# First version of a fused cross-attention and mixture-of-experts layer: five hand-synchronised engine programs, with the FFN of one batch item run alongside the attention of the next

A Trainium2 kernel in raw Bass, reviewed for correctness before it was run.

## The reference

~~~python
import numpy as np
import jax
import jax.numpy as jnp
def _softmax(x, axis=-1):
    return jax.nn.softmax(x, axis=axis)
def _gelu(x):
    return jax.nn.gelu(x, approximate=True)
def _silu(x):
    return jax.nn.silu(x)
def _sigmoid(x):
    return jax.nn.sigmoid(x)
def _layernorm(x, axis=-1, eps=1e-05):
    m = jnp.mean(x, axis=axis, keepdims=True)
    v = jnp.var(x, axis=axis, keepdims=True)
    return (x - m) / jnp.sqrt(v + eps)
def _scatter_add(tgt, idx, src, axis=0):
    return tgt.at[idx].add(src)
def _segment_sum(src, seg, n):
    return jax.ops.segment_sum(src, seg, n)
kernel_name = 'mk_xattn_ffn_d1_seqx_r8_a19e84'
def setup_inputs(seed: int=0):
    np.random.seed(seed)
    _w = jnp.asarray
    def _rec_inputs():
        import jax
        import jax.numpy as jnp
        _rk = jax.random.key(seed)
        x = -0.0002928 + 1 * jax.random.normal(jax.random.fold_in(_rk, 1), (4, 512, 128), jnp.float32)
        _lenS = 512 - jax.random.randint(jax.random.fold_in(_rk, 7), (4,), 0, max(1, 512 // 4) + 1, jnp.int32)
        _lenS2 = 32 - jax.random.randint(jax.random.fold_in(_rk, 8), (4,), 0, max(1, 32 // 4) + 1, jnp.int32)
        _ctx_1024P = jax.random.normal(jax.random.fold_in(_rk, 11), (4, 16, 128), jnp.float32)
        _ctx_1024c = jax.random.dirichlet(jax.random.fold_in(_rk, 511), 0.3 * jnp.ones((16,), jnp.float32), (4, 32))
        _ctx_1024t = jnp.einsum('bsk,bkd->bsd', _ctx_1024c, _ctx_1024P)
        _ctx_1024t = _ctx_1024t * jax.lax.rsqrt(jnp.mean(jnp.square(_ctx_1024t)) + 1e-12) * 0.953939
        ctx_1024 = -1.39393e-06 + 0.999914 * (_ctx_1024t + 0.3 * jax.random.normal(jax.random.fold_in(_rk, 611), (4, 32, 128), jnp.float32))
        _validS = jnp.arange(512)[None, :] < _lenS[:, None]
        _validS2 = jnp.arange(32)[None, :] < _lenS2[:, None]
        _causal = jnp.tril(jnp.ones((512, 512), dtype=bool))
        mask_Bx1xSxS2_ff0 = jnp.where(jnp.ones((4, 1, 512, 32), dtype=bool), 0.0, -1000000000.0).astype(jnp.float32)
        return (x, ctx_1024, mask_Bx1xSxS2_ff0)
    x, ctx_1024, mask_Bx1xSxS2_ff0 = _rec_inputs()
    def _L0_xattn_setup():
        import jax, jax.numpy as jnp
        import numpy as np
        B, S, D, H = (2, 256, 128, 16)
        HD = D // H
        def _split_heads(x):
            b, s, _ = x.shape
            return x.reshape(b, s, H, HD).transpose(0, 2, 1, 3)
        key = jax.random.key(seed)
        ks = jax.random.split(key, 12)
        init = lambda k, shape: jax.random.normal(k, shape, dtype=jnp.float32) * (1.0 / np.sqrt(shape[0]))
        return {'q': jax.random.normal(ks[0], (B, S, D), dtype=jnp.float32), 'k': jax.random.normal(ks[1], (B, S, D), dtype=jnp.float32), 'v': jax.random.normal(ks[2], (B, S, D), dtype=jnp.float32), 'mask': jnp.zeros((B, 1, S, S), dtype=jnp.float32), 'Wq': init(ks[3], (D, D)), 'bq': jnp.zeros((D,), jnp.float32), 'Wk': init(ks[4], (D, D)), 'bk': jnp.zeros((D,), jnp.float32), 'Wv': init(ks[5], (D, D)), 'bv': jnp.zeros((D,), jnp.float32), 'Wo': init(ks[6], (D, D)), 'bo': jnp.zeros((D,), jnp.float32)}
    _L0_xattn_all = _L0_xattn_setup()
    _L0_xattn_in = {k: v for k, v in _L0_xattn_all.items() if k in ('Wq', 'bq', 'Wk', 'bk', 'Wv', 'bv', 'Wo', 'bo')}
    del _L0_xattn_all
    def _L0_ffn_setup():
        import jax, jax.numpy as jnp
        import numpy as np
        QMAX = 127.0
        def _quant_dequant(w):
            scale = jnp.max(jnp.abs(w), axis=-1, keepdims=True) / QMAX
            scale = jnp.maximum(scale, 1e-08)
            q = jnp.clip(jnp.round(w / scale), -QMAX, QMAX)
            return q * scale
        key = jax.random.key(seed)
        ks = jax.random.split(key, 7)
        B, S, D, F, E, NS = (2, 256, 128, 256, 8, 1)
        std = 1.0 / np.sqrt(D)
        x = jax.random.normal(ks[0], (B, S, D), dtype=jnp.float32)
        router_w = _quant_dequant(jax.random.normal(ks[1], (E, D), dtype=jnp.float32) * std)
        router_b = jnp.zeros((E,), dtype=jnp.float32)
        w_up = _quant_dequant(jax.random.normal(ks[2], (E, F, D), dtype=jnp.float32) * std)
        w_down = _quant_dequant(jax.random.normal(ks[3], (E, D, F), dtype=jnp.float32) / np.sqrt(F))
        shared_w_up = _quant_dequant(jax.random.normal(ks[4], (NS, F, D), dtype=jnp.float32) * std)
        shared_w_down = _quant_dequant(jax.random.normal(ks[5], (NS, D, F), dtype=jnp.float32) / np.sqrt(F))
        return {'x': x, 'router_w': router_w, 'router_b': router_b, 'w_up': w_up, 'w_down': w_down, 'shared_w_up': shared_w_up, 'shared_w_down': shared_w_down}
    _L0_ffn_all = _L0_ffn_setup()
    _L0_ffn_in = {k: v for k, v in _L0_ffn_all.items() if k in ('router_w', 'router_b', 'w_up', 'w_down', 'shared_w_up', 'shared_w_down')}
    del _L0_ffn_all
    return {'x': x, 'ctx_1024': ctx_1024, 'mask_Bx1xSxS2_ff0': mask_Bx1xSxS2_ff0, 'L0_xattn_Wq': _L0_xattn_in['Wq'], 'L0_xattn_bq': _L0_xattn_in['bq'], 'L0_xattn_Wk': _L0_xattn_in['Wk'], 'L0_xattn_bk': _L0_xattn_in['bk'], 'L0_xattn_Wv': _L0_xattn_in['Wv'], 'L0_xattn_bv': _L0_xattn_in['bv'], 'L0_xattn_Wo': _L0_xattn_in['Wo'], 'L0_xattn_bo': _L0_xattn_in['bo'], 'L0_ffn_router_w': _L0_ffn_in['router_w'], 'L0_ffn_router_b': _L0_ffn_in['router_b'], 'L0_ffn_w_up': _L0_ffn_in['w_up'], 'L0_ffn_w_down': _L0_ffn_in['w_down'], 'L0_ffn_shared_w_up': _L0_ffn_in['shared_w_up'], 'L0_ffn_shared_w_down': _L0_ffn_in['shared_w_down']}
def reference(x, ctx_1024, mask_Bx1xSxS2_ff0, L0_xattn_Wq, L0_xattn_bq, L0_xattn_Wk, L0_xattn_bk, L0_xattn_Wv, L0_xattn_bv, L0_xattn_Wo, L0_xattn_bo, L0_ffn_router_w, L0_ffn_router_b, L0_ffn_w_up, L0_ffn_w_down, L0_ffn_shared_w_up, L0_ffn_shared_w_down):
    import jax
    import jax.numpy as jnp
    def _L0_xattn_ref(q, k, v, mask, Wq, bq, Wk, bk, Wv, bv, Wo, bo):
        import jax, jax.numpy as jnp
        import numpy as np
        B, S, D, H = (2, 256, 128, 16)
        HD = D // H
        def _split_heads(x):
            b, s, _ = x.shape
            return x.reshape(b, s, H, HD).transpose(0, 2, 1, 3)
        qh = _split_heads(q @ Wq + bq)
        kh = _split_heads(k @ Wk + bk)
        vh = _split_heads(v @ Wv + bv)
        scores = jnp.einsum('bhqd,bhkd->bhqk', qh, kh) / jnp.sqrt(jnp.float32(D))
        scores = scores + mask * -1000000000.0
        attn = jax.nn.softmax(scores, axis=-1)
        out = jnp.einsum('bhqk,bhkd->bhqd', attn, vh)
        out = out.transpose(0, 2, 1, 3).reshape(q.shape[0], -1, D)
        return out @ Wo + bo
    def _L0_ffn_ref(x, router_w, router_b, w_up, w_down, shared_w_up, shared_w_down):
        import jax, jax.numpy as jnp
        import numpy as np
        QMAX = 127.0
        def _quant_dequant(w):
            scale = jnp.max(jnp.abs(w), axis=-1, keepdims=True) / QMAX
            scale = jnp.maximum(scale, 1e-08)
            q = jnp.clip(jnp.round(w / scale), -QMAX, QMAX)
            return q * scale
        B, S, D = x.shape
        E = router_w.shape[0]
        TOPK = 2
        xt = x.reshape(-1, D)
        logits = xt @ router_w.T + router_b
        probs = jax.nn.softmax(logits, axis=-1)
        top_vals, top_idx = jax.lax.top_k(probs, TOPK)
        top_vals = top_vals / jnp.sum(top_vals, axis=-1, keepdims=True)
        combine = jnp.sum(jax.nn.one_hot(top_idx, E, dtype=xt.dtype) * top_vals[..., None], axis=1)
        h = jnp.einsum('td,efd->tef', xt, w_up)
        y = jnp.einsum('tef,edf->ted', jax.nn.silu(h), w_down)
        out = jnp.einsum('ted,te->td', y, combine)
        hs = jnp.einsum('td,sfd->tsf', xt, shared_w_up)
        out = out + jnp.einsum('tsf,sdf->td', jax.nn.silu(hs), shared_w_down)
        return out.reshape(B, S, D)
    x = x + _L0_xattn_ref(_layernorm(x, axis=-1), ctx_1024, ctx_1024, mask_Bx1xSxS2_ff0, L0_xattn_Wq, L0_xattn_bq, L0_xattn_Wk, L0_xattn_bk, L0_xattn_Wv, L0_xattn_bv, L0_xattn_Wo, L0_xattn_bo)
    x = x + _L0_ffn_ref(_layernorm(x, axis=-1), L0_ffn_router_w, L0_ffn_router_b, L0_ffn_w_up, L0_ffn_w_down, L0_ffn_shared_w_up, L0_ffn_shared_w_down)
    return x
_drawn_inputs = setup_inputs
def setup_inputs(seed=0):
    import zlib
    import numpy as np
    out = dict(_drawn_inputs(seed))
    spreads = {'L0_xattn_bq': (0.0, 0.405),
     'L0_xattn_bk': (0.0, 0.8),
     'L0_xattn_bv': (0.0, 0.1),
     'L0_xattn_bo': (0.0, 0.1),
     'L0_ffn_router_b': (0.0, 0.1)}
    factors = {}
    for name, (base, spread) in spreads.items():
        noise = np.random.default_rng([zlib.crc32(name.encode()), seed]).standard_normal(out[name].shape)
        drawn = base * np.exp(spread * noise) if base else spread * noise
        out[name] = jnp.asarray(drawn.astype(out[name].dtype))
    for name, factor in factors.items():
        out[name] = (out[name] * factor).astype(out[name].dtype)
    return out
~~~

## The kernel

A first version; none has passed the check yet.

The kernel computes layernorm, 16-head cross-attention, a second layernorm, a top-2 router and eight experts plus a shared one, for four batch items. It overlaps the attention of item `w` with the FFN of item `w - 1` in an 18-step schedule that PE, ACT and DVE follow in the same order. Score, router and up-projection products use float32r high and low parts in three accumulating matmuls, to keep near-fp32 precision at lower cost. All eight PSUM banks are assigned by hand, and counting semaphores order every hand-over.

~~~python
from contextlib import ExitStack
import numpy as np
import concourse.bass as bass
from concourse import mybir
F32 = mybir.dt.float32
F32R = mybir.dt.float32r
BF16 = mybir.dt.bfloat16
U32 = mybir.dt.uint32
ALU = mybir.AluOpType
ACT = mybir.ActivationFunctionType
AX_X = mybir.AxisListType.X
P = 128
B, S, D = 4, 512, 128
CTX = 32
H, HD = 16, 8
GH = P // CTX
NG = H // GH
NT = S // P
E, F = 8, 256
NE = E + 1
FC = F // P
NU = NE * FC
TOPK = 2
PARTS = 3
SCALE = 1.0 / float(np.sqrt(np.float32(D)))
MASK_SCALE = -1000000000.0
LN_EPS = 1e-5
C_IDENT = 0
C_HEAD = C_IDENT + P
C_GROUP = C_HEAD + H
C_ONES = C_GROUP + GH
C_IOTA = C_ONES + CTX
C_PICK = C_IOTA + E
C_END = C_PICK + E * P
def shape_constants():
    c = np.zeros((P, C_END), np.float32)
    p = np.arange(P)
    c[:, C_IDENT:C_HEAD] = np.eye(P, dtype=np.float32)
    c[:, C_HEAD:C_GROUP] = p[:, None] // HD == np.arange(H)[None, :]
    c[:, C_GROUP:C_ONES] = p[:, None] // CTX == np.arange(GH)[None, :]
    c[:, C_ONES:C_IOTA] = p[:, None] // CTX == np.arange(CTX)[None, :] // HD
    c[:, C_IOTA:C_PICK] = np.arange(E)[None, :]
    rows = np.arange(PARTS * E)
    pick = rows[:, None] % E == np.arange(E)[None, :]
    c[: PARTS * E, C_PICK:] = np.repeat(pick, P, axis=1)
    return c
def xattn_moe(nc: bass.Bass, x, ctx_t, mask, wq, bq, wk, bk, wv, bv, wo, bo,
              router_t, router_b, w_up_t, w_down_t, consts, out):
    with ExitStack() as stack:
        def sb(name, shape, dt=F32):
            return stack.enter_context(nc.sbuf_tensor(name, shape, dt))
        def bank(name):
            return stack.enter_context(nc.psum_tensor(name, [P, S], F32))
        def sem(name):
            return stack.enter_context(nc.semaphore(name))
        cst = sb("cst", [P, C_END])
        ident = cst[:, C_IDENT:C_HEAD]
        pick = sb("pick", [PARTS * E, E * P], BF16)
        ident16 = sb("ident16", [P, P], BF16)
        xin = sb("xin", [P, B, NT, D])
        msk = sb("msk", [P, B, NT, CTX])
        ctxt = sb("ctxt", [D, B * CTX])
        ctxrep = sb("ctxrep", [D, B, GH, CTX])
        wq_s, wk_s, wv_s, wo_s = sb("wq_s", [D, D]), sb("wk_s", [D, D]), sb("wv_s", [D, D]), sb("wo_s", [D, D])
        bq_s, bk_s = sb("bq_s", [D, 1]), sb("bk_s", [D, 1])
        bv_s, bo_s, rb_s = sb("bv_s", [P, D]), sb("bo_s", [P, D]), sb("rb_s", [P, E])
        rt = sb("rt", [D, E])
        rt_hi, rt_lo = sb("rt_hi", [D, E], F32R), sb("rt_lo", [D, E], F32R)
        wup = sb("wup", [D, NE * F])
        wup_hi, wup_lo = sb("wup_hi", [D, NE * F], F32R), sb("wup_lo", [D, NE * F], F32R)
        wdn = sb("wdn", [P, NU, D])
        kt = sb("kt", [D, B * CTX])
        kblk = sb("kblk", [D, B, H, CTX])
        kblk_hi, kblk_lo = sb("kblk_hi", [D, B, H * CTX], F32R), sb("kblk_lo", [D, B, H * CTX], F32R)
        vrep = sb("vrep", [P, B, D])
        vblk = sb("vblk", [P, B, D])
        eps = sb("eps", [P, 2 * NT])
        stats = sb("stats", [P, NT, 6])
        mv = sb("mv", [P, 2, NT, 2])
        vareps = sb("vareps", [P, NT])
        rstd = sb("rstd", [P, 2, NT])
        xn = sb("xn", [P, NT, D])
        xnt = sb("xnt", [D, S])
        qt_hi, qt_lo = sb("qt_hi", [D, S], F32R), sb("qt_lo", [D, S], F32R)
        score = sb("score", [P, NT, H, CTX])
        rowmax = sb("rowmax", [P, NT, H])
        prob = sb("prob", [P, NT, H * CTX])
        probt = sb("probt", [P, NG, S])
        rsum = sb("rsum", [D, S])
        ot = sb("ot", [D, S])
        xb = sb("xb", [P, B, NT, D])
        x2 = sb("x2", [P, B, NT, D])
        xn2 = sb("xn2", [P, NT, D])
        x2t_hi, x2t_lo = sb("x2t_hi", [D, S], F32R), sb("x2t_lo", [D, S], F32R)
        logit = sb("logit", [P, NT, E])
        top = sb("top", [P, NT, 8])
        topi = sb("topi", [P, NT, 8], U32)
        lead = sb("lead", [P, NT])
        tanh = sb("tanh", [P, NT])
        topw = sb("topw", [P, NT, TOPK])
        hot = sb("hot", [P, TOPK, NT, E])
        comb = sb("comb", [P, NT, E])
        rest1, rest2 = sb("rest1", [P, NT, E]), sb("rest2", [P, NT, E])
        parts = sb("parts", [P, NT, PARTS, E], BF16)
        combt = sb("combt", [PARTS * E, S], BF16)
        silu = sb("silu", [P, 4, S])
        act_in = sb("act_in", [P, 4, S])
        yt = sb("yt", [D, S])
        res = sb("res", [P, B, NT, D])
        hid = [bank("hid0"), bank("hid1")]
        yacc = bank("yacc")
        cbc = bank("cbc")
        sc = bank("sc")
        tp = bank("tp")
        pv = bank("pv")
        mx = bank("mx")
        in_x = [sem(f"in_x{b}") for b in range(B)]
        in_ctx, in_cst, in_wq, in_kv, in_mask = sem("in_ctx"), sem("in_cst"), sem("in_wq"), sem("in_kv"), sem("in_mask")
        in_bias, in_wo, in_router, in_up, in_down = sem("in_bias"), sem("in_wo"), sem("in_router"), sem("in_up"), sem("in_down")
        out_stored = sem("out_stored")
        k_done, v_done = sem("k_done"), sem("v_done")
        xt_done, q_done, s_done, ptr_done, pv_done = sem("xt_done"), sem("q_done"), sem("s_done"), sem("ptr_done"), sem("pv_done")
        wo_done, x2t_done, logit_done, ct_done, cbc_done = sem("wo_done"), sem("x2t_done"), sem("logit_done"), sem("ct_done"), sem("cbc_done")
        up_done, down_done, outt_done = sem("up_done"), sem("down_done"), sem("outt_done")
        upw_hi, xnt_copied, qhi_ready, prob_ready, pt_copied = sem("upw_hi"), sem("xnt_copied"), sem("qhi_ready"), sem("prob_ready"), sem("pt_copied")
        x2hi_ready, tanh_ready, silu_ready, yt_ready = sem("x2hi_ready"), sem("tanh_ready"), sem("silu_ready"), sem("yt_ready")
        dve_step = sem("dve_step")
        kt_ready, kblk0_ready, vblk_ready, const_ready, upw_lo = sem("kt_ready"), sem("kblk0_ready"), sem("vblk_ready"), sem("const_ready"), sem("upw_lo")
        stats_ready, xn_ready, qlo_ready, max_ready, ot_ready = sem("stats_ready"), sem("xn_ready"), sem("qlo_ready"), sem("max_ready"), sem("ot_ready")
        score_evac = sem("score_evac")
        x2_ready, stats2_ready, xn2_ready, x2lo_ready = sem("x2_ready"), sem("stats2_ready"), sem("xn2_ready"), sem("x2lo_ready")
        logit_ready, lead_ready, parts_ready, combt_ready, scaled_ready = sem("logit_ready"), sem("lead_ready"), sem("parts_ready"), sem("combt_ready"), sem("scaled_ready")
        res_ready = sem("res_ready")
        pool_step = sem("pool_step")
        eps_ready, rstd_ready, rstd2_ready, shifted_ready, xb_ready, kblk_ready = sem("eps_ready"), sem("rstd_ready"), sem("rstd2_ready"), sem("shifted_ready"), sem("xb_ready"), sem("kblk_ready")
        def scaled_upto(n):
            return (n // NU) * (NU - FC) + n % NU - FC + 1
        block = stack.enter_context(nc.Block())
        @block.sync
        def _(sp):
            sp.dma_start(xin[:, 0], x[0].rearrange("(p j) d -> p j d", j=NT)).then_inc(in_x[0], 16)
            sp.dma_start(cst[:, :], consts).then_inc(in_cst, 16)
            sp.dma_start(wq_s[:, :], wq).then_inc(in_wq, 16)
            sp.dma_start(bq_s[:, :], bq.rearrange("(d a) -> d a", a=1)).then_inc(in_wq, 16)
            sp.dma_start(msk[:, :, :, :], mask.rearrange("b a (p j) k -> p (b a) j k", j=NT)).then_inc(in_mask, 16)
            sp.dma_start(wo_s[:, :], wo).then_inc(in_wo, 16)
            sp.dma_start(wup[:, :], w_up_t).then_inc(in_up, 16)
            sp.dma_start(wdn[:, :, :], w_down_t).then_inc(in_down, 16)
            for b in range(1, B):
                sp.dma_start(xin[:, b], x[b].rearrange("(p j) d -> p j d", j=NT)).then_inc(in_x[b], 16)
            for b in range(B):
                sp.wait_ge(res_ready, b + 1)
                sp.dma_start(out[b].rearrange("(p j) d -> p j d", j=NT), res[:, b]).then_inc(out_stored, 16)
            sp.wait_ge(out_stored, 16 * B)
        @block.gpsimd
        def _(pool):
            steps = [0]
            def own(ins):
                steps[0] += 1
                ins.then_inc(pool_step, 1)
                pool.wait_ge(pool_step, steps[0])
            def root(src, dst, done):
                own(nc.gpsimd.tensor_scalar(vareps[:, :], mv[:, src, :, 1], LN_EPS, None, ALU.add))
                nc.gpsimd.tensor_tensor(rstd[:, src, :], vareps[:, :], eps[:, 0:NT], ALU.pow).then_inc(done, 1)
            nc.gpsimd.memset(eps[:, :], -0.5).then_inc(eps_ready, 1)
            pool.wait_ge(eps_ready, 1)
            for w in range(B):
                pool.wait_ge(stats_ready, w + 1)
                root(0, 0, rstd_ready)
                if w == 0:
                    pool.wait_ge(in_bias, 16 * 3)
                pool.wait_ge(in_x[w], 16)
                nc.gpsimd.tensor_tensor(xb[:, w], xin[:, w], bo_s[:, :].unsqueeze(1).broadcast_to([P, NT, D]),
                                        ALU.add).then_inc(xb_ready, 1)
                if w + 1 < B:
                    pool.wait_ge(kt_ready, 1)
                    k_next = kt[:, (w + 1) * CTX:(w + 2) * CTX].unsqueeze(1).broadcast_to([D, H, CTX])
                    heads = cst[:, C_HEAD:C_GROUP].unsqueeze(2).broadcast_to([D, H, CTX])
                    own(nc.gpsimd.tensor_tensor(kblk[:, w + 1], k_next, heads, ALU.mult))
                    flat = kblk[:, w + 1].rearrange("p h k -> p (h k)")
                    own(nc.gpsimd.tensor_copy(kblk_hi[:, w + 1], flat))
                    nc.gpsimd.tensor_tensor(kblk_lo[:, w + 1], flat, kblk_hi[:, w + 1].bitcast(F32),
                                            ALU.subtract).then_inc(kblk_ready, 1)
                for j in range(NT):
                    pool.wait_ge(max_ready, NT * w + j + 1)
                    nc.gpsimd.tensor_tensor(score[:, j], score[:, j], rowmax[:, j].unsqueeze(2).broadcast_to([P, H, CTX]),
                                            ALU.subtract).then_inc(shifted_ready, 1)
                pool.wait_ge(stats2_ready, w + 1)
                root(1, 1, rstd2_ready)
        @block.scalar
        def _(act):
            act.dma_start(ctxt[:, :], ctx_t[:, :, 0, :]).then_inc(in_ctx, 16)
            act.dma_start(wk_s[:, :], wk).then_inc(in_kv, 16)
            act.dma_start(bk_s[:, :], bk.rearrange("(d a) -> d a", a=1)).then_inc(in_kv, 16)
            act.dma_start(wv_s[:, :], wv).then_inc(in_kv, 16)
            act.dma_start(ctxrep[:, :, :, :], ctx_t).then_inc(in_ctx, 16)
            act.dma_start(bv_s[:, :], bv.partition_broadcast(P)).then_inc(in_bias, 16)
            act.dma_start(bo_s[:, :], bo.partition_broadcast(P)).then_inc(in_bias, 16)
            act.dma_start(rb_s[:, :], router_b.partition_broadcast(P)).then_inc(in_bias, 16)
            act.dma_start(rt[:, :], router_t).then_inc(in_router, 16)
            def silu_chunk(n):
                act.wait_ge(up_done, n + 1)
                f = n % FC
                if n % NU < FC:
                    if n >= 4:
                        act.wait_ge(down_done, n - 3)
                    nc.scalar.activation(act_in[:, n % 4], hid[f][:, :], ACT.Silu).then_inc(silu_ready, 1)
                else:
                    if (n - 4) % NU >= FC and n >= 4:
                        act.wait_ge(scaled_ready, scaled_upto(n - 4))
                    nc.scalar.activation(silu[:, n % 4], hid[f][:, :], ACT.Silu).then_inc(silu_ready, 1)
            def attention(b, s):
                if s == 1:
                    act.wait_ge(xt_done, b + 1)
                    nc.scalar.activation(xnt[:, :], tp[:, :], ACT.Copy).then_inc(xnt_copied, 1)
                if s == 2:
                    act.wait_ge(q_done, b + 1)
                    nc.scalar.activation(qt_hi[:, :], mx[:, :], ACT.Identity, bias=bq_s[:, :]).then_inc(qhi_ready, 1)
                if s == 8:
                    act.wait_ge(shifted_ready, NT * (b + 1))
                    nc.scalar.activation(prob[:, :, :], score[:, :, :, :].rearrange("p j h k -> p j (h k)"),
                                         ACT.Exp).then_inc(prob_ready, 1)
                if 9 <= s < 9 + NT:
                    j = s - 9
                    act.wait_ge(ptr_done, NT * b + j + 1)
                    nc.scalar.activation(probt[:, :, j * P:(j + 1) * P], tp[:, :].rearrange("p (g t) -> p g t", g=NG),
                                         ACT.Copy).then_inc(pt_copied, 1)
                if s == 17:
                    act.wait_ge(x2t_done, b + 1)
                    nc.scalar.activation(x2t_hi[:, :], tp[:, :], ACT.Copy).then_inc(x2hi_ready, 1)
            act.wait_ge(in_up, 16)
            nc.scalar.activation(wup_hi[:, :], wup[:, :], ACT.Copy).then_inc(upw_hi, 1)
            for w in range(B + 1):
                f = w - 1
                if f >= 0:
                    for c in range(FC):
                        silu_chunk(NU * f + c)
                    act.wait_ge(lead_ready, w)
                    nc.scalar.activation(tanh[:, :], lead[:, :], ACT.Tanh, scale=0.5).then_inc(tanh_ready, 1)
                for s in range(NU):
                    if f >= 0 and s % 2 == 0 and s // 2 + 1 < NE:
                        for c in range(FC):
                            silu_chunk(NU * f + FC * (s // 2 + 1) + c)
                    if w < B:
                        attention(w, s)
                if f >= 0:
                    act.wait_ge(down_done, NU * w)
                    nc.scalar.activation(yt[:, :], yacc[:, :], ACT.Copy).then_inc(yt_ready, 1)
        @block.vector
        def _(dve):
            steps = [0]
            def own(ins):
                steps[0] += 1
                ins.then_inc(dve_step, 1)
                dve.wait_ge(dve_step, steps[0])
            def layernorm_stats(src, which, done):
                for j in range(NT):
                    last = nc.vector.bn_stats(stats[:, j, :], src[:, j, :])
                own(last)
                for j in range(NT):
                    last = nc.vector.bn_aggr(mv[:, which, j, :], stats[:, j, :])
                last.then_inc(done, 1)
            def layernorm_apply(dst, src, which, done):
                for j in range(NT):
                    last = nc.vector.tensor_scalar(dst[:, j, :], src[:, j, :], mv[:, which, j, 0:1], rstd[:, which, j:j + 1],
                                                   ALU.subtract, ALU.mult)
                last.then_inc(done, 1)
            def setup_keys():
                dve.wait_ge(in_cst, 16)
                nc.vector.tensor_copy(pick[:, :], cst[0:PARTS * E, C_PICK:C_END])
                nc.vector.tensor_copy(ident16[:, :], ident).then_inc(const_ready, 1)
                dve.wait_ge(k_done, 1)
                nc.vector.tensor_scalar(kt[:, :], mx[:, 0:B * CTX], bk_s[:, :], SCALE, ALU.add, ALU.mult).then_inc(kt_ready, 1)
                dve.wait_ge(kt_ready, 1)
                own(nc.vector.tensor_tensor(kblk[:, 0], kt[:, 0:CTX].unsqueeze(1).broadcast_to([D, H, CTX]),
                                            cst[:, C_HEAD:C_GROUP].unsqueeze(2).broadcast_to([D, H, CTX]), ALU.mult))
                flat = kblk[:, 0].rearrange("p h k -> p (h k)")
                own(nc.vector.tensor_copy(kblk_hi[:, 0], flat))
                nc.vector.tensor_tensor(kblk_lo[:, 0], flat, kblk_hi[:, 0].bitcast(F32), ALU.subtract).then_inc(kblk0_ready, 1)
            def setup_values():
                dve.wait_ge(v_done, 1)
                dve.wait_ge(in_bias, 16 * 3)
                own(nc.vector.tensor_tensor(vrep[:, :, :], pv[:, :].rearrange("p (b d) -> p b d", b=B),
                                            bv_s[:, :].unsqueeze(1).broadcast_to([P, B, D]), ALU.add))
                groups = cst[:, C_GROUP:C_ONES].unsqueeze(1).unsqueeze(3).broadcast_to([P, B * NG, GH, HD])
                nc.vector.tensor_tensor(vblk[:, :, :].rearrange("p b (g j d) -> p (b g) j d", g=NG, j=GH),
                                        vrep[:, :, :].rearrange("p b (g j d) -> p (b g) j d", g=NG, j=GH),
                                        groups, ALU.mult).then_inc(vblk_ready, 1)
            def setup_experts():
                dve.wait_ge(upw_hi, 1)
                nc.vector.tensor_tensor(wup_lo[:, :], wup[:, :], wup_hi[:, :].bitcast(F32), ALU.subtract)
                dve.wait_ge(in_router, 16)
                own(nc.vector.tensor_copy(rt_hi[:, :], rt[:, :]))
                nc.vector.tensor_tensor(rt_lo[:, :], rt[:, :], rt_hi[:, :].bitcast(F32), ALU.subtract).then_inc(upw_lo, 1)
            def attention(b, s):
                if s == 0:
                    dve.wait_ge(in_x[b], 16)
                    layernorm_stats(xin[:, b], 0, stats_ready)
                if s == 1:
                    dve.wait_ge(rstd_ready, b + 1)
                    layernorm_apply(xn, xin[:, b], 0, xn_ready)
                if s == 2:
                    dve.wait_ge(qhi_ready, b + 1)
                    nc.vector.scalar_tensor_tensor(qt_lo[:, :], mx[:, :], bq_s[:, :], qt_hi[:, :].bitcast(F32),
                                                   ALU.add, ALU.subtract).then_inc(qlo_ready, 1)
                if 3 <= s < 3 + NT:
                    j = s - 3
                    if j == 0 and b == 0:
                        dve.wait_ge(in_mask, 16)
                    dve.wait_ge(s_done, NT * b + j + 1)
                    nc.vector.scalar_tensor_tensor(score[:, j], msk[:, b, j].unsqueeze(1).broadcast_to([P, H, CTX]), MASK_SCALE,
                                                   sc[:, :].rearrange("p (h k) -> p h k", h=H),
                                                   ALU.mult, ALU.add).then_inc(score_evac, 1)
                    dve.wait_ge(score_evac, NT * b + j + 1)
                    nc.vector.tensor_reduce(rowmax[:, j], score[:, j], AX_X, ALU.max).then_inc(max_ready, 1)
                if s == 13:
                    dve.wait_ge(pv_done, b + 1)
                    own(nc.vector.reciprocal(rsum[:, :], mx[:, :]))
                    nc.vector.tensor_tensor(ot[:, :], pv[:, :], rsum[:, :], ALU.mult).then_inc(ot_ready, 1)
                if s == 15:
                    dve.wait_ge(wo_done, b + 1)
                    dve.wait_ge(xb_ready, b + 1)
                    nc.vector.tensor_tensor(x2[:, b], tp[:, :].rearrange("p (j d) -> p j d", j=NT), xb[:, b],
                                            ALU.add).then_inc(x2_ready, 1)
                    dve.wait_ge(x2_ready, b + 1)
                    layernorm_stats(x2[:, b], 1, stats2_ready)
                if s == 16:
                    dve.wait_ge(rstd2_ready, b + 1)
                    layernorm_apply(xn2, x2[:, b], 1, xn2_ready)
                if s == 17:
                    dve.wait_ge(x2hi_ready, b + 1)
                    nc.vector.tensor_tensor(x2t_lo[:, :], tp[:, :], x2t_hi[:, :].bitcast(F32), ALU.subtract).then_inc(x2lo_ready, 1)
            def route(f):
                dve.wait_ge(logit_done, f + 1)
                nc.vector.tensor_tensor(logit[:, :, :], mx[:, 0:NT * E].rearrange("p (j e) -> p j e", j=NT),
                                        rb_s[:, :].unsqueeze(1).broadcast_to([P, NT, E]), ALU.add).then_inc(logit_ready, 1)
                dve.wait_ge(logit_ready, f + 1)
                for j in range(NT):
                    last = nc.vector.max(top[:, j, :], logit[:, j, :])
                own(last)
                nc.vector.tensor_tensor(lead[:, :], top[:, :, 0], top[:, :, 1], ALU.subtract).then_inc(lead_ready, 1)
                for j in range(NT):
                    last = nc.vector.max_index(topi[:, j, :], top[:, j, :], logit[:, j, :])
                own(last)
                for k in range(TOPK):
                    last = nc.vector.tensor_tensor(hot[:, k], cst[:, C_IOTA:C_PICK].unsqueeze(1).broadcast_to([P, NT, E]),
                                                   topi[:, :, k:k + 1].broadcast_to([P, NT, E]), ALU.is_equal)
                dve.wait_ge(tanh_ready, f + 1)
                nc.vector.tensor_scalar(topw[:, :, 0], tanh[:, :], 0.5, 0.5, ALU.mult, ALU.add)
                own(nc.vector.tensor_scalar(topw[:, :, 1], tanh[:, :], -0.5, 0.5, ALU.mult, ALU.add))
                for k in range(TOPK):
                    last = nc.vector.tensor_tensor(hot[:, k], hot[:, k], topw[:, :, k:k + 1].broadcast_to([P, NT, E]), ALU.mult)
                own(last)
                own(nc.vector.tensor_tensor(comb[:, :, :], hot[:, 0], hot[:, 1], ALU.add))
                own(nc.vector.tensor_copy(parts[:, :, 0, :], comb[:, :, :]))
                own(nc.vector.tensor_tensor(rest1[:, :, :], comb[:, :, :], parts[:, :, 0, :], ALU.subtract))
                own(nc.vector.tensor_copy(parts[:, :, 1, :], rest1[:, :, :]))
                own(nc.vector.tensor_tensor(rest2[:, :, :], rest1[:, :, :], parts[:, :, 1, :], ALU.subtract))
                nc.vector.tensor_copy(parts[:, :, 2, :], rest2[:, :, :]).then_inc(parts_ready, 1)
                dve.wait_ge(ct_done, f + 1)
                nc.vector.tensor_copy(combt[:, :], tp[0:PARTS * E, 0:S // 2].bitcast(BF16)).then_inc(combt_ready, 1)
            def scale_chunk(n):
                e = n % NU // FC
                dve.wait_ge(silu_ready, n + 1)
                dve.wait_ge(cbc_done, (n // NU) * E + e)
                if n >= 4:
                    dve.wait_ge(down_done, n - 3)
                nc.vector.tensor_tensor(act_in[:, n % 4], silu[:, n % 4], cbc[:, :], ALU.mult).then_inc(scaled_ready, 1)
            for w in range(B + 1):
                f = w - 1
                if f >= 0:
                    route(f)
                for s in range(NU):
                    if f >= 0 and s % 2 == 0 and s >= FC:
                        for c in range(FC):
                            scale_chunk(NU * f + s + c)
                    if w < B:
                        attention(w, s)
                    if w == 0 and s == 0:
                        setup_keys()
                    if w == 0 and s == 2:
                        setup_values()
                    if w == 0 and s == 7:
                        setup_experts()
                    if f >= 1 and s == 1:
                        dve.wait_ge(outt_done, f)
                        nc.vector.tensor_tensor(res[:, f - 1], pv[:, :].rearrange("p (j d) -> p j d", j=NT), x2[:, f - 1],
                                                ALU.add).then_inc(res_ready, 1)
            dve.wait_ge(outt_done, B)
            nc.vector.tensor_tensor(res[:, B - 1], pv[:, :].rearrange("p (j d) -> p j d", j=NT), x2[:, B - 1],
                                    ALU.add).then_inc(res_ready, 1)
        @block.tensor
        def _(pe):
            def split_product(dst, stationary, moving):
                (s_hi, s_lo), (m_hi, m_lo) = stationary, moving
                nc.tensor.matmul(dst, s_hi, m_hi, start=True, stop=False)
                nc.tensor.matmul(dst, s_lo, m_hi, start=False, stop=False)
                return nc.tensor.matmul(dst, s_hi, m_lo, start=False, stop=True)
            def up(n):
                c = n % NU
                if n >= FC:
                    pe.wait_ge(silu_ready, n - FC + 1)
                w = slice(c * P, (c + 1) * P)
                split_product(hid[n % FC][:, :], (wup_hi[:, w], wup_lo[:, w]), (x2t_hi[:, :], x2t_lo[:, :])).then_inc(up_done, 1)
            def down(n):
                c = n % NU
                if c == 0 and n:
                    pe.wait_ge(yt_ready, n // NU)
                if c < FC:
                    pe.wait_ge(silu_ready, n + 1)
                else:
                    pe.wait_ge(scaled_ready, scaled_upto(n))
                nc.tensor.matmul(yacc[:, :], wdn[:, c, :], act_in[:, n % 4], start=(c == 0), stop=(c == NU - 1)).then_inc(down_done, 1)
            def broadcast_weights(f, e):
                if e == 1:
                    pe.wait_ge(combt_ready, f + 1)
                n = NU * f + FC * e - 1
                if scaled_upto(n) > 0:
                    pe.wait_ge(scaled_ready, scaled_upto(n))
                nc.tensor.matmul(cbc[:, :], pick[:, (e - 1) * P:e * P], combt[:, :], start=True, stop=True).then_inc(cbc_done, 1)
            def turn_output(f):
                pe.wait_ge(yt_ready, f + 1)
                for j in range(NT):
                    last = nc.tensor.transpose(pv[:, j * P:(j + 1) * P], yt[:, j * P:(j + 1) * P], ident)
                last.then_inc(outt_done, 1)
            def route(f):
                pe.wait_ge(x2lo_ready, f + 1)
                for j in range(NT):
                    t = slice(j * P, (j + 1) * P)
                    last = split_product(mx[:, j * E:(j + 1) * E], (x2t_hi[:, t], x2t_lo[:, t]), (rt_hi[:, :], rt_lo[:, :]))
                last.then_inc(logit_done, 1)
            def turn_weights(f):
                pe.wait_ge(parts_ready, f + 1)
                for j in range(NT):
                    last = nc.tensor.transpose(tp[0:PARTS * E, j * P // 2:(j + 1) * P // 2].bitcast(BF16),
                                               parts[:, j].rearrange("p a e -> p (a e)"), ident16[:, :])
                last.then_inc(ct_done, 1)
            def attention(b, s):
                if s == 1:
                    pe.wait_ge(xn_ready, b + 1)
                    for j in range(NT):
                        last = nc.tensor.transpose(tp[:, j * P:(j + 1) * P], xn[:, j, :], ident)
                    last.then_inc(xt_done, 1)
                if s == 2:
                    if b == 0:
                        pe.wait_ge(in_wq, 32)
                        pe.wait_ge(kt_ready, 1)
                    else:
                        pe.wait_ge(logit_ready, b)
                    pe.wait_ge(xnt_copied, b + 1)
                    nc.tensor.matmul(mx[:, :], wq_s[:, :], xnt[:, :], start=True, stop=True).then_inc(q_done, 1)
                if 3 <= s < 3 + NT:
                    j = s - 3
                    if j == 0:
                        pe.wait_ge(qlo_ready, b + 1)
                        if b == 0:
                            pe.wait_ge(kblk0_ready, 1)
                        else:
                            pe.wait_ge(kblk_ready, b)
                    if NT * b + j:
                        pe.wait_ge(score_evac, NT * b + j)
                    t = slice(j * P, (j + 1) * P)
                    split_product(sc[:, :], (qt_hi[:, t], qt_lo[:, t]), (kblk_hi[:, b], kblk_lo[:, b])).then_inc(s_done, 1)
                if 9 <= s < 9 + NT:
                    j = s - 9
                    pe.wait_ge(prob_ready, b + 1)
                    if j:
                        pe.wait_ge(pt_copied, NT * b + j)
                    for g in range(NG):
                        last = nc.tensor.transpose(tp[:, g * P:(g + 1) * P], prob[:, j, g * P:(g + 1) * P], ident)
                    last.then_inc(ptr_done, 1)
                if s == 13:
                    pe.wait_ge(pt_copied, NT * (b + 1))
                    if b == 0:
                        pe.wait_ge(vblk_ready, 1)
                    if b >= 2:
                        pe.wait_ge(res_ready, b - 1)
                    for g in range(NG):
                        rows = slice(g * CTX, (g + 1) * CTX)
                        nc.tensor.matmul(pv[rows, :], vblk[:, b, rows], probt[:, g, :], start=True, stop=True)
                    for g in range(NG):
                        rows = slice(g * CTX, (g + 1) * CTX)
                        last = nc.tensor.matmul(mx[rows, :], cst[:, C_ONES:C_IOTA], probt[:, g, :], start=True, stop=True)
                    last.then_inc(pv_done, 1)
                if s == 15:
                    pe.wait_ge(ot_ready, b + 1)
                    if b == 0:
                        pe.wait_ge(in_wo, 16)
                    for j in range(NT):
                        last = nc.tensor.matmul(tp[:, j * D:(j + 1) * D], ot[:, j * P:(j + 1) * P], wo_s[:, :], start=True, stop=True)
                    last.then_inc(wo_done, 1)
                if s == 17:
                    pe.wait_ge(xn2_ready, b + 1)
                    for j in range(NT):
                        last = nc.tensor.transpose(tp[:, j * P:(j + 1) * P], xn2[:, j, :], ident)
                    last.then_inc(x2t_done, 1)
            pe.wait_ge(in_ctx, 32)
            pe.wait_ge(in_kv, 48)
            nc.tensor.matmul(mx[:, 0:B * CTX], wk_s[:, :], ctxt[:, :], start=True, stop=True).then_inc(k_done, 1)
            for b in range(B):
                last = nc.tensor.matmul(pv[:, b * D:(b + 1) * D], ctxrep[:, b].rearrange("d j k -> d (j k)"), wv_s[:, :],
                                        start=True, stop=True)
            last.then_inc(v_done, 1)
            pe.wait_ge(in_cst, 16)
            pe.wait_ge(const_ready, 1)
            for w in range(B + 1):
                f = w - 1
                if f >= 0:
                    route(f)
                    if f == 0:
                        pe.wait_ge(upw_lo, 1)
                    for c in range(FC):
                        up(NU * f + c)
                    if f >= 1:
                        turn_output(f - 1)
                for s in range(NU):
                    e = s // 2
                    if f >= 0 and s % 2 == 0 and e + 1 < NE:
                        for c in range(FC):
                            up(NU * f + FC * (e + 1) + c)
                        if e == 0:
                            turn_weights(f)
                            broadcast_weights(f, 1)
                            if f == 0:
                                pe.wait_ge(in_down, 16)
                    if f >= 0 and s % 2 == 1:
                        down(NU * f + FC * e)
                        if e >= 1 and e + 1 < NE:
                            broadcast_weights(f, e + 1)
                        down(NU * f + FC * e + 1)
                    if w < B:
                        attention(w, s)
            turn_output(B - 1)
def kernel(**inputs):
    import numpy as _np
    import concourse.bacc as _bacc
    from concourse import mybir as _mybir
    from concourse.bass_utils import run_bass_kernel_spmd as _run
    a = {k: _np.asarray(v) for k, v in inputs.items()}
    w_up = _np.concatenate([a["L0_ffn_shared_w_up"], a["L0_ffn_w_up"]])
    w_down = _np.concatenate([a["L0_ffn_shared_w_down"], a["L0_ffn_w_down"]])
    ctx_t = _np.broadcast_to(a["ctx_1024"].transpose(2, 0, 1)[:, :, None, :], (D, B, GH, CTX))
    laid_out = {
        "x": a["x"],
        "ctx_t": ctx_t,
        "mask": a["mask_Bx1xSxS2_ff0"],
        "wq": a["L0_xattn_Wq"], "bq": a["L0_xattn_bq"],
        "wk": a["L0_xattn_Wk"], "bk": a["L0_xattn_bk"],
        "wv": a["L0_xattn_Wv"], "bv": a["L0_xattn_bv"],
        "wo": a["L0_xattn_Wo"], "bo": a["L0_xattn_bo"],
        "router_t": a["L0_ffn_router_w"].T, "router_b": a["L0_ffn_router_b"],
        "w_up_t": w_up.reshape(NE * F, D).T,
        "w_down_t": w_down.reshape(NE, D, FC, P).transpose(3, 0, 2, 1).reshape(P, NU, D),
        "consts": shape_constants(),
    }
    nc = _bacc.Bacc("TRN2", target_bir_lowering=False, num_devices=1)
    arrays, args = {}, []
    for name, value in laid_out.items():
        value = _np.ascontiguousarray(value)
        arrays[f"in_{name}"] = value
        args.append(nc.dram_tensor(f"in_{name}", value.shape, _mybir.dt.from_np(value.dtype), kind="ExternalInput").ap())
    args.append(nc.dram_tensor("out_0", (B, S, D), _mybir.dt.float32, kind="ExternalOutput").ap())
    xattn_moe(nc, *args)
    r = _run(nc, [arrays], core_ids=[0])
    return r.results[0]["out_0"]
~~~

## The check

The check is the build for the chip, then a run in the instruction-level simulator with its race detector on. The run must end, and the outputs must be finite and agree with the reference within bounds. The ways it can end:

A. it passes
B. a data race: two accesses to the same memory (SBUF, PSUM or DRAM) that nothing orders, a PSUM bank conflict among them
C. a semaphore race: a wait that different increments can meet, or an increment or clear that is not ordered with a wait and can change what the wait sees
D. deadlock or hang: instructions wait on each other for ever, whether the build finds the cycle, the simulator stops, or the run times out
E. NaN or inf turns up in an output or on the way
F. wrong values: finite, but they differ from the reference by more than the check allows
G. a read of memory that was never written or still holds another tile's data, or an access out of bounds
H. the build refuses the kernel: no space, an operand or instruction that the hardware rules do not allow, or a check of the builder such as low-precision accumulation
I. the chip stops the program with an error

## The review, before the run

**PSUM banks.**
- `hid`: `up(n)` waits `silu_ready >= n-1`, so chunk n-2 has been read before its bank is rewritten.
- `cbc`: `broadcast_weights(f, e)` waits `scaled_upto(18f+2e-1) = 16f+2e-2`, which covers every chunk of expert e-1. Readers wait `cbc_done >= 8f+e`, and eight broadcasts run per item.
- `yacc`: `down` at c==0 waits `yt_ready >= f`. ACT copies only after `down_done >= 18w`.
- `sc`: each product waits `score_evac >= 4b+j`.
- `mx`: K, Q, row sums and logits take turns, guarded by `kt_ready`, `qlo_ready`, `ot_ready` and `logit_ready`. DVE reads Q only after `qhi_ready`, so ACT and DVE do not collide there.
- `tp`: `xnt_copied`, `pt_copied`, `xn2_ready`, `x2lo_ready` and `combt_ready` each stand before the next write.
- `pv`: at s==13 PE waits `res_ready >= b-1` for b>=2.

The final `turn_output(3)` has no direct wait on `res[2]`. `down(56)` waits `scaled_ready >= 49`, and DVE issues that scaling at s=2, after the `res[2]` add at s=1. In-order DVE completion therefore closes it.

**SBUF reuse.**
- `act_in` and `silu` have four slots. Writers of `act_in` wait `down_done >= n-3`.
- ACT skips its `silu` wait when n-4 was a shared chunk. For n=22 the slot's last user is chunk 14, and chunk 20 already waited for scaling through chunk 16.
- `x2t_hi` is rewritten after `x2t_done` at s=17; the last `up` is at s=14.
- `probt`, `prob`, `xnt`, `qt_hi`, `score`, `yt`, `combt` and `lead` are each protected by a later PE or DVE signal on the same chain.
- `route(0)` reads `rt_lo` before `upw_lo` is waited. `x2lo_ready` comes later in DVE order than `setup_experts`, so this is ordered.

**Same-engine hazards.** DVE and Pool read-after-write pairs go through `own` or a named semaphore. `hot` is multiplied after the `own` on `topw`, which lies behind its write.

**Semaphores.** There are 68, each incremented by one engine or by a group of DMAs. Shared DMA semaphores are waited at their full totals: 32, 48 and 64.

**Deadlock.** At step s=2e DVE needs silu from ACT s=2e-2, a broadcast from PE s=2e-1 and downs from PE s=2e-3. PE at 2e+1 needs DVE at 2e. Every dependence points backward or within the step without a cycle. `up(3)` needs only shared silu, which precedes the tanh, so `turn_weights` is reachable.

**Space and shapes.** SBUF comes to about 178 KB per partition, below the roughly 208 KiB usable. PSUM uses exactly eight 2 KiB banks. The Trainium skill's PSUM page says a matmul marked first clears written bits over the whole bank in the quadrants it writes. Router groups in `mx` are each finished before the next starts, and the four `rows` outputs use different quadrants. The bf16 transposes have even, aligned runs. Pool never touches PSUM, and no DVE instruction takes two PSUM inputs.

**Values.** The token order (p j) is consistent from load to store. `kblk`, `vblk` and the ones block select the right heads. `tanh(0.5*lead)` gives the normalised top-2 weights exactly. The three bf16 parts carry about 24 bits of the combine weight. Scaling before the down-projection equals scaling after it. Exp sees non-positive inputs and row sums are at least one. Residual risk is a router near-tie, around a percent over 2048 tokens.

**Least trusted place.** Builder acceptance is the weakest point. `act.dma_start(ctxt[:, :], ctx_t[:, :, 0, :])` pairs a [128,128] destination with a [128,4,32] source; the element counts match but the ranks differ. Other candidates are PE outputs starting at partition 96, Pool writes in float32r, `ALU.pow` on Pool, and `is_equal` between fp32 and uint32. The skill's tensor-engine page lists 96 as a legal tile start, and nothing in the pages forbids the others.

A 0.65, B 0.08, C 0.02, D 0.03, E 0.01, F 0.05, G 0.02, H 0.13, I 0.01

Forecast: A

## The result

The version passed the check.

## Why

The build accepted the kernel, the run ended, the race detector found nothing and the outputs agreed. No run with a part left out is shown, so the slips below are read from the code and were not run.

**`hid` banks.** PE, before chunk n, executes `pe.wait_ge(silu_ready, n - FC + 1)`. With `FC = 2` this asks for n-1 silus, which are chunks 0 to n-2, so the bank's last reader has finished. Asking for one fewer would let `up` overwrite a bank that ACT may still be reading (not run).

**`cbc` and the skipped shared chunks.** `scaled_upto` drops the two shared chunks of each item, because only expert chunks raise `scaled_ready`. Before expert e's broadcast it gives 16f + 2e - 2, exactly all scalings up to expert e-1. Counting 18 scalings per item instead would demand 18f + 2e - 2. For f = 1 and e = 1 that is 18, while DVE has made only 16 and waits for that very broadcast, so it would hang (not run).

**Rotating slots.** `act_in` has two writers, ACT for shared chunks and DVE for experts. Both wait `down_done` at n-3, so the matmul on chunk n-4, the slot's last user, is complete. ACT skips its `silu` wait when n-4 is shared. Chunk 22 reuses the slot of chunk 14, and chunk 20 earlier waited for 15 scalings, of which chunk 14 is the 13th.

**`mx`, `tp` and `pv`.** Each bank serves several purposes in turn.
- For `mx`, the query matmul waits `logit_ready` or `kt_ready`. The row sums come after `qlo_ready`, and the logits after `ot_ready`. ACT reads the query first, and DVE waits `qhi_ready`.
- For `tp`, the next writer always follows `xnt_copied`, `pt_copied`, `xn2_ready`, `x2lo_ready` or `combt_ready`.
- For `pv`, step 13 has `pe.wait_ge(res_ready, b - 1)`. Read from the code it looks redundant: at step 3 PE has already waited for `qlo_ready`, which DVE raises at step 2, after the `res` add at step 1 in DVE order (not run without it). The last `turn_output` has no such wait; it is ordered through `down`, whose `scaled_ready` counts come after the `res` add in DVE order.

**No cycle.** PE issues `up` for chunks 2 and 3 of an item before `turn_weights`. ACT issues the two shared silus before it waits for `lead_ready`. So those two `up` calls wait on no expert silu of the same item. DVE then gets its tanh, and PE gets `parts_ready`. Moving the shared silus behind the tanh would still leave `lead_ready` reachable, but moving the tanh behind the silus of expert 2 would close a cycle: PE issues their `up` calls after `turn_weights`, which needs the tanh (not run).

**Same-engine dependences.** On DVE and Pool, a result that the next instruction reads passes through `own` or a named semaphore, such as `score_evac` before `tensor_reduce`.

**Numbers.** Keys are scaled once by `SCALE`. The exponential sees score minus row maximum, and each head's sum is at least one. `tanh(lead/2)` times plus or minus a half, plus a half, is the two-way softmax of the top two logits, which equals the renormalised top-2 weights. Of the four partial products of high and low parts, the split products omit only low times low.

**Build.** The rank mismatch in `act.dma_start(ctxt[:, :], ctx_t[:, :, 0, :])`, the float32r writes by Pool, `ALU.pow` and the fp32 against uint32 `is_equal` were all accepted and gave right values here.

**Not settled.** The margin of the error is not shown. It is open how close any token came to a router tie, whether other input draws pass, and which other waits are redundant.

## On a chip

The Trainium skill's "ScalarE activation tables: per-element evaluation and per-set limits" page gives Exp a shipped bound of 400 ulp, and this kernel uses Exp, Silu and Tanh. Nothing shown includes a chip run, so accuracy, timing and whether every operand form accepted here also executes there remain open.

## The review in hindsight

The forecast was right. What decided it was walking each PSUM bank with its wait values, above all `scaled_upto` giving `16f+2e-2` before a broadcast, and closing one place without a direct wait, the last `turn_output`, through DVE order. The same care on the skipped `silu` wait at n=22 ruled out a race on that slot.

The place it trusted least, builder acceptance with the [128,128] against [128,4,32] copy, turned out harmless. The review had only matching element counts to go on there, so keeping 0.13 for H was reasonable.

There are two real weaknesses. The router near-tie risk, "around a percent over 2048 tokens", has no derivation, and the result does not confirm the figure. The line that clears `probt`, `prob`, `xnt`, `qt_hi`, `score`, `yt`, `combt` and `lead` "by a later PE or DVE signal on the same chain" names no wait for any of them. For instance `score` needs the chain from `shifted_ready` to `prob_ready` to the next item's `s_done`. The conclusion holds, but a reader cannot check it from that line.

## What to carry to other kernels

When only some trips raise a semaphore, write the wait value as a function of the trip and evaluate it at the first trip of the second outer iteration, where a wrong count per iteration first shows as a race or a hang. When a PSUM bank serves several purposes, list its writers and readers in order and name the wait between each pair, including pairs ordered only through a third engine. Where a slot's wait is skipped for some trips, find the slot's true last user and the earlier wait that covers it.
